# A change to a kernel

A Trainium2 kernel in raw Bass. Each change is traced through the code before it is run; then its result is given, and at the end why.

## The inputs

The reference program's inputs, by name, type and shape:

~~~text
x: float32 [12500, 256]
src: int32 [200000]
dst: int32 [200000]
L0_gnn_eps: float32 [1]
L0_gnn_W1: float32 [256, 512]
L0_gnn_b1: float32 [512]
L0_gnn_W2: float32 [512, 256]
L0_gnn_b2: float32 [256]
L0_gnn_gamma: float32 [256]
L0_gnn_beta: float32 [256]
L0_ffn_gate_w: float32 [256, 8]
L0_ffn_gate_b: float32 [8]
L0_ffn_w1: float32 [8, 256, 1024]
L0_ffn_b1: float32 [8, 1024]
L0_ffn_w2: float32 [8, 1024, 256]
L0_ffn_b2: float32 [8, 256]
~~~

## The kernel

This version passes the check below. Parts that the changes do not touch are left out, as marked.

~~~python
import math
from contextlib import ExitStack
from dataclasses import dataclass
import numpy as np
import concourse.bass as bass
from concourse import mybir
ALU = mybir.AluOpType
ACT = mybir.ActivationFunctionType
AX = mybir.AxisListType
RMAX = bass.bass_isa.ReduceOp.max
F32 = mybir.dt.float32
F16 = mybir.dt.float16
I32 = mybir.dt.int32
P = 128
N = 12500
D = 256
NE = 200000
NX = 8
F = 1024
CAP = -(-5 * N // (4 * NX))
# ... lines 21 to 24 left out
QT = 4
QN = QT * P
NQ = -(-N // QN)
NB = NQ * QT
# ... lines 29 to 37 left out
FIRST = tuple(sum(sum(tiles) for tiles in UNIT_TILES[:u]) for u in range(NU + 1))
HT = FIRST[NU]
# ... lines 40 to 49 left out
NG = -(-(ET - HT) // GT)
# ... lines 51 to 60 left out
SLOTS = QN * -(-CAP // QN)
SG = SLOTS // QN
ROW = D + 12
R5 = 5
# ... lines 65 to 67 left out
assert NQ % R5 == 0 and D == 2 * P and PAD_DST >= N
assert EP % PT == 0 and HT % PT == 0 and HI * P >= N and KEY <= 2 * D
MIX = 4
PIECES = 2
TILES, MIXED = {}, {}
# ... lines 73 to 85 left out
ORDER = sorted(AT, key=lambda q: AT[q]) + [NQ - 1]
assert sorted(ORDER) == list(range(NQ)) and PIECES * RG * MIX * XK == HI - HI % XK
# ... lines 88 to 98 left out
def walk(engine, stages, count, ring):
    def step(s):
        for stage, lag in stages:
            if 0 <= s - lag < count:
                stage(s - lag, (s - lag) % ring, (s - lag) // ring)
    for s in range(ring):
        step(s)
    with engine.Fori(1, count // ring - 1) as it:
        for j in range(ring):
            for stage, lag in stages:
                stage(it * ring + j - lag, (j - lag) % ring, it if j >= lag else it - 1)
    for s in range(count - ring, count + max(lag for _, lag in stages)):
        step(s)
def wait_count(engine, sem, value, register, step=1):
    if isinstance(value, int):
        engine.wait_ge(sem, value)
    else:
        engine.wait_ge(sem, register)
        engine.reg_add(register, register, step)
def counter(engine, name, start):
    register = engine.alloc_register(name)
    engine.reg_mov(register, start)
    return register
def at(q, n=1):
    return bass.ds(q * n, n)
def kernel_program(nc, x, src, dst, src_tail, dst_tail, eps, W1, b1, W2, b2, gamma, beta, gate_w, gate_b,
                   w1, xb1, w2, xb2, out):
    table = nc.dram_tensor("table", (P, NB, 2 * D), F16, kind="Internal").ap()
    rows_of = nc.dram_tensor("rows_of", (P, EP), I32, kind="Internal").ap()
    targets = nc.dram_tensor("targets", (P, EP), I32, kind="Internal").ap()
    buf = nc.dram_tensor("slot_rows", (NX * SLOTS, ROW), F32, kind="Internal").ap()
    with ExitStack() as whole:
# ... lines 131 to 137 left out
        halves = Halves(keep("halves", [P, 4, 2, DK * F], F16), keep("b1_two", [P, 2, FC], F32),
                        keep("tile_words", [1, NX // 2], I32))
        with ExitStack() as gnn:
            def hold(name, shape, dt):
                return gnn.enter_context(nc.sbuf_tensor(name, shape, dt))
            nodes = hold("nodes", [P, NQ, QT * D], F32)
            stats = hold("stats", [P, DK, NQ * 6], F32)
            gam = hold("gam", [P, DK], F32)
            bet = hold("bet", [P, DK], F32)
            with ExitStack() as edges:
                def lend(name, shape, dt):
                    return edges.enter_context(nc.sbuf_tensor(name, shape, dt))
                words, cols = halves.lend(I32, NG), halves.lend(I32, HG)
                plan = Plan(
                    cold=lend("cold", [P, NG * GT], F32), key=lend("key", [P, HT], F32), low=lend("low", [P, HT], F32),
                    words=words, cols=cols,
                    unit=lend("unit", [P, NU], I32), least=lend("least", [P, NG], F32),
                    above=lend("above", [P, NG], F32), below=lend("below", [P, NG], F32),
                    upper=lend("upper", [P, NU], F32), lower=lend("lower", [P, NU], F32),
                    general=lend("general", [P, 1], I32), base=lend("base", [P, NB], F32),
# ... lines 158 to 163 left out
                with ExitStack() as signals:
                    norm = stage_norm(nc, signals, x, src, dst, src_tail, dst_tail, eps, b1, b2, gamma, beta, table,
# ... lines 166 to 168 left out
                    stage_edges(nc, norm, halves, table, rows_of, targets, buf, ident, nodes, plan, stats, w1f, w2f, W1, W2, W1s,
# ... lines 170 to 223 left out
def stage_norm(nc, signals, x, src, dst, src_tail, dst_tail, eps, b1, b2, gamma, beta, table, rows_of, targets,
               ident, epsc, nodes, plan, halves, w1f, w2f, W1s, W2s, b1s, b2s, gam, bet):
    with ExitStack() as ctx:
        def sb(name, shape, dt):
            return ctx.enter_context(nc.sbuf_tensor(name, shape, dt))
        def sem(name):
            return signals.enter_context(nc.semaphore(name))
        xin = flat32(plan.counts).bitcast(F32)[:, 0:R5 * QT * D].rearrange("p (r t d) -> p r t d", r=R5, t=QT)
        src_all = flat32(w1f).bitcast(I32)[:, 0:EP]
        dsti = flat32(w2f).bitcast(I32)[:, 0:EP]
        ranges_of = flat32(w1f).bitcast(I32)[:, EP:EP + NP]
# ... lines 235 to 240 left out
        row_no = halves.lend(I32, EP)
# ... lines 242 to 247 left out
        block = rest[:, HT:HT + 2 * NP].bitcast(I32).rearrange("p (a n) -> p a n", a=2)
        block8 = rest[:, HT + 2 * NP:HT + 2 * NP + 2 * NG].rearrange("p (a n) -> p a n", a=2)
        hot_min = flat32(W2s)[:, 0:HT]
        bound = flat32(W2s)[:, HT:HT + NG]
        gmin = flat32(W1s)[:, 0:HG]
        gmini = flat32(W1s).bitcast(I32)[:, HG:2 * HG]
        spans = flat32(W1s)[:, 2 * HG:2 * HG + NG]
        spani = flat32(W1s).bitcast(I32)[:, 2 * HG + NG:2 * HG + 2 * NG]
        blocki = flat32(W2s).bitcast(I32)[:, HT + NG:HT + 3 * NG].rearrange("p (a g) -> p a g", a=2)
# ... lines 257 to 264 left out
        turnf = sb("n_turnf", [P, NU], I32)
# ... lines 266 to 275 left out
        def norm_sync(sp):
            def load(q, j, rnd):
                if not (isinstance(rnd, int) and rnd == 0):
                    sp.wait_ge(s_xn, q - R5 + 1)
                if isinstance(q, int) and q == NQ - 1:
                    sp.dma_start(xin[:, j, 0, :], x[q * QN:q * QN + P, :]).then_inc(s_x[j], 16)
                    sp.dma_start(xin[0:N - q * QN - P, j, 1, :], x[q * QN + P:N, :]).then_inc(s_x[j], 16)
# ... lines 283 to 289 left out
            for q in range(2):
                load(q, q, 0)
# ... lines 292 to 296 left out
            for q in range(2, R5):
                load(q, q, 0)
            for it in range(1, NQ // R5 - 1):
                for j in range(R5):
                    store(it * R5 + j - R5, j, it - 1)
                    load(it * R5 + j, j, it)
# ... lines 303 to 306 left out
            for q in range(NQ - R5, NQ):
                store(q - R5, q % R5, q // R5 - 1)
                load(q, q % R5, q // R5)
            for q in range(NQ - R5, NQ):
                store(q, q % R5, q // R5)
            for j in range(R5):
                sp.wait_ge(s_tab[j], 16 * (NQ // R5))
            sp.wait_ge(s_kept, 32)
        def norm_gpsimd(pool):
# ... lines 316 to 320 left out
            for a, b, least in BOUNDS:
                nc.gpsimd.memset(bound[:, a:b], float(least)).then_inc(s_const, 1)
# ... lines 323 to 338 left out
        def norm_scalar(act):
# ... lines 340 to 358 left out
            normed = counter(act, "n_normed", R5)
            walk(act, [(std, 0), (parts, 1)], NQ, R5)
            act.wait_ge(s_w, 64)
        def norm_vector(dve):
# ... lines 363 to 365 left out
            stat_seen = counter(dve, "n_stat_seen", R5 + 1)
# ... lines 367 to 374 left out
            def stat(q, j, rnd):
                if isinstance(q, int) and q == NQ - 1:
# ... lines 377 to 386 left out
            def norm(q, j, rnd):
# ... lines 388 to 398 left out
            def extremes():
# ... lines 400 to 402 left out
                for tiles, a, b in ((ends[:, hot_to], 0, HT // PT), (plan.cold[:, :], HT // PT, NP)):
                    by_four = tiles.rearrange("p (g t) -> p g t", t=PT)
# ... lines 405 to 409 left out
                dve.sem_inc(s_ends, 1)
            def sources():
# ... lines 412 to 419 left out
                dve.sem_inc(s_rows, 1)
                then(nc.vector.scalar_tensor_tensor(out=kone, in0=high, scalar=float(TW), in1=ends[:, hot_to],
                                                    op0=ALU.mult, op1=ALU.add))
            def windows():
# ... lines 424 to 446 left out
                then(nc.vector.tensor_tensor(wrong[3], block8[:, 0, :], bound, ALU.add))
# ... lines 448 to 493 left out
            def columns():
# ... lines 495 to 509 left out
            walk(dve, [(stat, 0), (norm, 1), (low, 2), (ranges, 0)], NQ, R5)
            windows()
            words()
            columns()
            dve.wait_ge(s_rng, link[0])
            dve.sem_inc(s_plan, 1)
        return Norm(norm_sync, norm_gpsimd, norm_scalar, norm_vector, s_tab, s_kept, s_lo, s_self, s_plan, s_id)
def stage_edges(nc, norm, halves, table, rows_of, targets, buf, ident, nodes, plan, stats, w1f, w2f, W1, W2, W1s, W2s, b1s,
                b2s):
    with ExitStack() as ctx:
        def sb(name, shape, dt):
            return ctx.enter_context(nc.sbuf_tensor(name, shape, dt))
        def psum(name, shape, dt):
            return ctx.enter_context(nc.psum_tensor(name, shape, dt))
        def sem(name):
            return ctx.enter_context(nc.semaphore(name))
        OR = 6
        BANKS = 4
        LAST = P * -(-(N - (NQ - 1) * QN) // P)
# ... lines 529 to 534 left out
        ranges_of = flat32(w1f).bitcast(I32)[:, EP:EP + NP]
        counts = plan.counts
        got = halves.lend(F16, RG, GT, 2 * D)
        idx = halves.lend(I32, RG, GT)
# ... lines 539 to 545 left out
        some = sb("e_some", [P, 2, PT], I32)
# ... lines 547 to 549 left out
        product = tally[:, BANKS - 1, :]
# ... lines 551 to 571 left out
        def ring_at(shift):
            return bass.ds(nc.s_assert_within(shift, 0, P - 1, skip_runtime_bounds_check_because="a remainder"), P)
# ... lines 574 to 579 left out
        def tiles_at(n, r):
            tiles = TILES.get(n, ())
            parts = (0, 0, 1, 2) if n in SPREAD or n == 0 else (0, 1, 2, 3)
            return tiles[len(tiles) * parts[r] // parts[RG]:len(tiles) * parts[r + 1] // parts[RG]]
# ... lines 584 to 594 left out
        with nc.Block() as block:
            @block.sync
            def _(sp):
                norm.sync(sp)
                def indices(n, r):
                    first = n * (RG * GT) + (HT + r * GT)
                    sp.dma_start(idx[:, r, :], rows_of[:, bass.ds(first, GT)]).then_inc(s_idx[r], 16)
                for r in range(RG):
                    indices(0, r)
                sp.wait_ge(norm.s_plan, 1)
# ... lines 605 to 630 left out
            def _(pool):
                norm.gpsimd(pool)
                pool.wait_ge(norm.s_kept, 32)
                nc.gpsimd.memset(zero[:, :], 0.0).then_inc(s_zero, 1)
                def gather(r):
                    for t in range(GT):
                        pool.indirect_dma_start(
                            got[:, r, t, :], None, table.rearrange("p h d -> (p h) d"),
                            bass.IndirectOffsetOnAxis(ap=idx[:, r, t:t + 1], axis=0)).then_inc(s_got[r], 16)
# ... lines 640 to 642 left out
                pinned = counter(pool, "pinned", 32)
                pool.wait_ge(norm.s_plan, 1)
                with pool.If(general_rounds(pool) > 0):
                    with pool.Fori(0, general_rounds(pool)):
                        pool.wait_ge(s_pin, pinned)
                        pool.reg_add(pinned, pinned, 32)
                        for t in range(PT):
                            pool.indirect_dma_start(
                                some_rows[:, t, :], None, table.rearrange("p h d -> (p h) d"),
                                bass.IndirectOffsetOnAxis(ap=some[:, 0, t:t + 1], axis=0)).then_inc(s_pgot, 16)
                    pool.wait_ge(s_zero, 1)
                done = counter(pool, "done", 2)
                free = counter(pool, "free", 1)
                have = counter(pool, "have", 32)
                with pool.Fori(0, SINGLE // RG):
                    for r in range(RG):
                        pool.wait_ge(s_idx[r], have)
                        pool.wait_ge(s_sum, done)
                        pool.reg_add(done, done, 1)
                        gather(r)
                    pool.reg_add(have, have, 16)
                with pool.Fori(0, NG // RG - SINGLE // RG - 1):
                    for r in range(RG):
                        pool.wait_ge(s_idx[r], have)
                        pool.wait_ge(s_free, free)
                        pool.reg_add(free, free, 1)
                        gather(r)
                    pool.reg_add(have, have, 16)
# ... lines 671 to 675 left out
            def _(pe):
                turn = counter(pe, "turn", 1)
                pe.sem_inc(s_pfree, 1)
                pe.wait_ge(s_init, 1)
                pe.wait_ge(norm.s_plan, 1)
                pe.wait_ge(norm.s_id, 2)
                with pe.If(general_rounds(pe) > 0):
                    with pe.Fori(0, general_rounds(pe)) as g:
                        first, end_ = block_range(pe, pe.value_load(ranges_of[0:1, at(g)], min_val=0, max_val=1 << 14))
                        pe.wait_ge(s_pgot, g * (16 * PT) + 16 * PT)
                        with pe.Fori(first, end_):
                            pe.wait_ge(s_phot, turn)
                            pe.wait_ge(s_padd, turn)
                            pe.reg_add(turn, turn, 1)
# ... lines 690 to 695 left out
                        pe.wait_ge(s_psum, pe.snap(pe.snap(turn) - 1))
                        pe.sem_inc(s_pfree, 1)
                    pe.reg_mov(turn, 1)
                pe.sem_inc(s_tile, OR)
                pe.sem_inc(s_used, 2)
# ... lines 701 to 712 left out
                def gathered(n, r):
# ... lines 714 to 716 left out
                    pe.reg_add(left, windows, 0)
                    with pe.Fori(0, left):
                        place = pe.snap(turn) % 2
                        pe.wait_ge(s_hot, turn)
                        pe.wait_ge(s_add, turn)
                        pe.reg_add(turn, turn, 1)
# ... lines 723 to 728 left out
                    pe.wait_ge(s_sum, turn)
                    pe.sem_inc(s_free, 1)
# ... lines 731 to 736 left out
                def piece(number):
# ... lines 738 to 741 left out
                    for k in range(width):
                        ins = nc.tensor.matmul(product, counts[:, k0 + k, 0:P], part[:, number % 2, k, :],
# ... lines 744 to 769 left out
                pe.reg_mov(turn, SINGLE + 1)
# ... lines 771 to 783 left out
                quad(NQ - 1, LAST)
            @block.scalar
            def _(act):
                norm.scalar(act)
                act.wait_ge(norm.s_lo, NQ)
                act.wait_ge(norm.s_self, 1)
# ... lines 790 to 813 left out
                act.wait_ge(norm.s_plan, 1)
# ... lines 815 to 823 left out
                quad(NQ - 1, LAST)
            @block.vector
            def _(dve):
                norm.vector(dve)
                turn = counter(dve, "turn", 1)
                last = counter(dve, "last", 0)
                nc.vector.memset(sums[:, :, :], 0.0).then_inc(s_init, 1)
                dve.wait_ge(s_init, 1)
                for q in range(OWN, NQ):
                    nc.vector.tensor_scalar(nodes[:, q, :], nodes[:, q, :], plan.selfs[:, 0:1], None,
                                            ALU.mult).then_inc(s_own2, 1)
                dve.wait_ge(norm.s_kept, 32)
                dve.wait_ge(s_own, OWN)
                dve.wait_ge(s_own2, NQ - OWN)
                def one_hot(rows, number, place, tiles, s_made):
                    nc.vector.tensor_scalar(rel[:, place, 0:tiles], rows, plan.base[:, block_no(number)], None,
                                            ALU.subtract).then_inc(s_made, 1)
                    dve.wait_ge(s_made, turn)
                    for t in range(tiles):
# ... lines 843 to 849 left out
                dve.sem_inc(s_padd, 1)
                with dve.If(general_rounds(dve) > 0):
                    with dve.Fori(0, general_rounds(dve)) as g:
# ... lines 853 to 856 left out
                        with dve.Fori(first, end_) as number:
                            one_hot(somef[:, :], dve.snap(number), 0, PT, s_prel).then_inc(s_phot, 1)
                            dve.wait_ge(s_psum, turn)
                            dve.wait_ge(s_padd, turn)
                            add_sums(0, dve.snap(number)).then_inc(s_padd, 1)
                            dve.reg_add(turn, turn, 1)
                    dve.wait_ge(s_padd, turn)
                    nc.vector.memset(sums[:, 0, 0:D], 0.0).then_inc(s_cleared, 1)
                    dve.wait_ge(s_cleared, 1)
                    dve.reg_mov(turn, 1)
                dve.sem_inc(s_sum, 1)
                dve.sem_inc(s_add, 1)
                dve.reg_mov(turn, SINGLE + 1)
                last_group = counter(dve, "last_group", SINGLE - 1)
# ... lines 871 to 878 left out
                def gathered_once(number):
# ... lines 880 to 892 left out
                    dve.reg_mov(last, dve.snap(word % P))
                def gathered(n, r):
# ... lines 895 to 898 left out
                    with dve.Fori(0, windows) as window:
                        place = dve.snap(dve.snap(turn) % 2)
# ... lines 901 to 903 left out
                        dve.wait_ge(s_rel, turn)
# ... lines 905 to 908 left out
                        dve.wait_ge(s_sum, turn)
                        dve.wait_ge(s_add, turn)
                        add_window(dve.snap(1 - place), group_no(dve.snap(last_group))).then_inc(s_add, 1)
                        dve.reg_mov(last, dve.snap(block + window))
                        dve.reg_mov(last_group, group)
                        dve.reg_add(turn, turn, 1)
# ... lines 915 to 924 left out
                def count(group):
# ... lines 926 to 930 left out
                    place = counts[:, :, bass.ds(column, TW)]
# ... lines 932 to 948 left out
                def spread(u, turns):
                    first = dve.snap(dve.value_load(plan.unit[0:1, u:u + 1], min_val=0, max_val=N) // P)
# ... lines 951 to 970 left out
                for n in range(NIT):
                    if n in MIXED and MIXED[n][1] == 0:
                        fold(MIXED[n][0])
                    for r in range(RG):
# ... lines 975 to 980 left out
                        if n in SPREAD and r == 0:
                            spread(SPREAD[n], n * RG + 2 if n * RG < SINGLE else turn)
                        for q in quads_at(n, r):
                            quad(q, n * RG + r + 2 if n * RG < SINGLE else turn)
                dve.wait_ge(s_sum, turn)
                dve.wait_ge(s_add, turn)
                then(add_window(dve.snap(dve.snap(dve.snap(turn) + 1) % 2), group_no(dve.snap(last_group))))
                quad(NQ - 1, turn)
                measure(NQ - 1, N - (NQ - 1) * QN)
@dataclass
class Route:
# ... lines 992 to 997 left out
    s_scat: object
# ... lines 999 to 1006 left out
def stage_route(nc, signals, x, gate_w, gate_b, buf, out, ident, epsc, nodes, stats, gam, bet, w1, xb1, w2, w1f, w2f,
                b1f, halves):
    with ExitStack() as ctx:
        def sb(name, shape, dt):
            return ctx.enter_context(nc.sbuf_tensor(name, shape, dt))
        def psum(name, shape, dt):
            return ctx.enter_context(nc.psum_tensor(name, shape, dt))
        def sem(name):
            return signals.enter_context(nc.semaphore(name))
# ... lines 1016 to 1050 left out
        tiles = sb("r_tiles", [1, 2, NX], I32)
        pad = sb("r_pad", [P, NB], F32)
        offset = sb("r_offset", [P, NB], F32)
        slots = sb("r_slots", [P, R5, QT], I32)
# ... lines 1055 to 1064 left out
        s_scat = [sem(f"r_scat{j}") for j in range(R5)]
# ... lines 1066 to 1071 left out
        def route_sync(sp):
# ... lines 1073 to 1075 left out
            def load(q, j, rnd):
                if not (isinstance(rnd, int) and rnd == 0):
                    sp.wait_ge(s_x2, q - R5 + 1)
                if isinstance(q, int) and q == NQ - 1:
                    sp.dma_start(xin[:, j, 0, :], x[q * QN:q * QN + P, :]).then_inc(s_x[j], 16)
                    sp.dma_start(xin[0:N - q * QN - P, j, 1, :], x[q * QN + P:N, :]).then_inc(s_x[j], 16)
# ... lines 1082 to 1084 left out
            def store(q, j, rnd):
                sp.wait_ge(s_x2, q + 1)
                if isinstance(q, int) and q == NQ - 1:
                    sp.dma_start(out[q * QN:q * QN + P, :], row[:, j, 0, 0:D]).then_inc(s_out[j], 16)
                    sp.dma_start(out[q * QN + P:N, :], row[0:N - q * QN - P, j, 1, 0:D]).then_inc(s_out[j], 16)
# ... lines 1090 to 1092 left out
            walk(sp, [(load, 0), (store, 3)], NQ, R5)
            for j in range(R5):
                sp.wait_ge(s_out[j], 16 * (NQ // R5) + (16 if j == (NQ - 1) % R5 else 0))
            for j in range(R5):
                sp.wait_ge(s_scat[j], 16 * QT * (NQ // R5))
        def route_gpsimd(pool):
# ... lines 1099 to 1108 left out
            bound = pool.to_reg(NX * SLOTS - 1)
            def scatter(q, j):
                pool.wait_ge(s_slot, q + 1)
                for t in range(QT):
                    pool.indirect_dma_start(
                        buf, bass.IndirectOffsetOnAxis(ap=slots[:, j, t:t + 1], axis=0), row[:, j, t, :], None,
                        bounds_check=bound, oob_is_err=False).then_inc(s_scat[j], 16)
            pool.wait_ge(s_rows, 1)
            for q in range(NQ):
                scatter(q, q % R5)
        def route_tensor(pe):
            def turn(q, j, rnd):
# ... lines 1121 to 1161 left out
            walk(pe, [(turn, 1), (counts, 4), (gate, 3), (turn_back, 2)], NQ, R5)
            pe.wait_ge(s_slot, NQ)
            nc.tensor.matmul(count[:, 0, :], ones[:, :], seen[:, NQ % R5, :], start=True, stop=True).then_inc(s_count, 1)
        def route_scalar(act):
# ... lines 1166 to 1170 left out
            def norm(q, j, rnd):
# ... lines 1172 to 1189 left out
            def columns(q, j, rnd):
# ... lines 1191 to 1194 left out
            walk(act, [(columns, 3), (rows, 2), (norm, 0), (std, 1)], NQ, R5)
# ... lines 1196 to 1198 left out
        def route_vector(dve):
# ... lines 1200 to 1215 left out
            nc.vector.tensor_scalar(pad[:, :], node1[:, :], float(N), SKIP, ALU.is_gt,
# ... lines 1217 to 1222 left out
            stat_seen = counter(dve, "r_stat_seen", R5)
            def add(q, j, rnd):
                dve.wait_ge(s_turn, q + 1)
                if isinstance(q, int) and q == NQ - 1:
# ... lines 1227 to 1229 left out
                if not (isinstance(rnd, int) and rnd == 0):
                    dve.wait_ge(s_out[j], rnd * 16)
                    dve.wait_ge(s_scat[j], rnd * (16 * QT))
# ... lines 1233 to 1242 left out
            def low_columns(q, j, rnd):
# ... lines 1244 to 1247 left out
            def norm(q, j, rnd):
# ... lines 1249 to 1319 left out
                placed(p, 2, nc.vector.tensor_reduce(pos[:, :], mine[:, :, :], AX.X, ALU.add))
                placed(p, 2)
                placed(p, 3, nc.vector.scalar_tensor_tensor(out=slot[:, :], in0=best[:, :], scalar=-float(SLOTS),
                                                            in1=pos[:, :], op0=ALU.mult, op1=ALU.add))
                placed(p, 4, nc.vector.tensor_scalar(over[:, :], pos[:, :], float(CAP), SKIP, ALU.is_gt, ALU.mult))
                placed(p, 4)
                placed(p, 5, nc.vector.tensor_tensor(slot2[:, :], slot[:, :], over[:, :], ALU.add))
                placed(p, 6, nc.vector.tensor_scalar(row[:, i, :, D + 2], node1[:, at(p, QT)], 1.0, None, ALU.mult))
                placed(p, 6)
                nc.vector.tensor_tensor(slots[:, i, :], slot2[:, :], offset[:, at(p, QT)],
                                        ALU.add).then_inc(s_slot, 1)
            walk(dve, [(low_columns, 3), (add, 1), (route, 3), (norm, 1)], NQ, R5)
            last_slots(NQ - 1, (NQ - 1) % R5)
            dve.wait_ge(s_count, NQ + 1)
            nc.vector.tensor_scalar(tiles[:, 0, :], count[0:1, 0, :], float(CAP), float(P - 1), ALU.min,
                                    ALU.add).then_inc(s_tiles, 1)
            dve.wait_ge(s_tiles, 1)
            nc.vector.tensor_scalar(tiles[:, 1, :], tiles[:, 0, :], 7, None, ALU.arith_shift_right).then_inc(s_tiles, 1)
# ... lines 1338 to 1343 stand in the diff
                                           in1=halves.w1h[:, 0, :, :], op0=ALU.mult, op1=ALU.subtract)
            nc.vector.scalar_tensor_tensor(out=halves.w2l[:, 0, :, :], in0=w2f[:, :, :], scalar=W_SCALE,
                                           in1=halves.w2h[:, 0, :, :], op0=ALU.mult, op1=ALU.subtract).then_inc(s_split, 1)
        return Route(route_sync, route_gpsimd, route_tensor, route_scalar, route_vector, s_out, s_scat, s_whi, s_split,
                     s_tiles)
def stage_experts(nc, route, buf, w1, xb1, w2, xb2, out, ident, w1f, w2f, b1f, halves):
    with ExitStack() as ctx:
        def sb(name, shape, dt):
            return ctx.enter_context(nc.sbuf_tensor(name, shape, dt))
        def psum(name, shape, dt):
            return ctx.enter_context(nc.psum_tensor(name, shape, dt))
        def sem(name):
            return ctx.enter_context(nc.semaphore(name))
        NS = NX * SG
        R8 = 2 * SG
        RR = 4
        RW = R8
        MB = 4
        GUARD, META = 6, 5
        w1h, w1l, w2h, w2l, b1s, words = halves.w1h, halves.w1l, halves.w2h, halves.w2l, halves.b1, halves.words
        b2s = sb("x_b2s", [P, 2, D], F32)
        row = sb("x_row", [P, RW, QT, ROW], F32)
        xn = sb("x_xn", [P, QT, D], F32)
        xTh = sb("x_xTh", [P, 2, DK, QN], F16)
        xTl = sb("x_xTl", [P, 2, DK, QN], F16)
        midf = sb("x_midf", [P, MB, QN], F32)
        midh = sb("x_midh", [P, 2, FC, QN], F16)
        midl = sb("x_midl", [P, 2, FC, QN], F16)
        ex = sb("x_ex", [P, QT, NX], F32)
        tot = sb("x_tot", [P, QT], F32)
        prob = sb("x_prob", [P, RW, QT], F32)
        gone = sb("x_gone", [P, QT], F32)
        nodei = sb("x_nodei", [P, RW, QT], I32)
        share = sb("x_share", [P, RW, QT], F32)
        b2p = sb("x_b2p", [P, 2, QT, D], F32)
        y = sb("x_y", [P, QT, D], F32)
        up1 = sb("x_up1", [P, QT, D], F32)
# ... lines 1381 to 1393 stand in the diff
            sem("x_down_s"), sem("x_exp"), sem("x_meta"), sem("x_yv"), sem("x_res_s"))
        def expert(j, rnd):
            return rnd * 2 + j // SG
        def tile_counts(engine):
            word = engine.alloc_register("round_word")
            engine.wait_ge(s_tiles, 3)
            def take(s, j, rnd):
                if j == 0:
                    engine.reg_mov(word, engine.value_load(words[0:1, at(rnd)], min_val=0, max_val=1023))
            def branch(own, j, work, skip, steps=1):
                if j == 0:
                    engine.reg_mov(own, word)
                used = engine.snap(engine.snap(own) % 32) if j < SG else engine.snap(engine.snap(own) // 32)
                base = j % SG * QT
                def between(low, high):
                    if high - low == 1:
                        return work(high * QT // steps) if high else skip()
                    middle = (low + high + 1) // 2
                    with engine.If(used > base + (middle - 1) * QT // steps):
                        between(middle, high)
                    with engine.Else():
                        between(low, middle)
                between(-1, steps)
            return take, branch
        with nc.Block() as block:
            @block.sync
            def _(sp):
                route.sync(sp)
                def weights(s, j, rnd):
                    e = expert(j, rnd)
                    if j % SG or (isinstance(s, int) and e + 1 >= NX):
                        return
                    if isinstance(s, int) and e == 0:
                        sp.wait_ge(s_split, 1)
                    else:
                        sp.wait_ge(s_res, e * SG)
                    fetch(e + 1, (j // SG + 1) % 2)
                def fetch(e, h):
                    load_expert(sp, nc, w1, xb1, w2, w1f, w2f, b1f, e, s_w)
                    bias(e, h)
                def bias(e, h):
                    sp.dma_start(b2s[:, h, :], xb2[at(e), :].broadcast_to((P, D))).then_inc(s_w, 16)
                def load(s, j, rnd):
                    if not (isinstance(s, int) and s < RW):
                        sp.wait_ge(s_res, s - RW + 1)
# ... lines 1439 to 1449 stand in the diff
                bound = pool.to_reg(N - 1)
                def low_hidden(s, j, rnd):
                    def work(tiles):
                        cols = slice(0, tiles * P)
                        if not (isinstance(s, int) and s < 2):
                            pool.wait_ge(s_down, s - 1)
                        for c in range(FC):
                            pool.wait_ge(s_mid, s * FC + c + 1)
                            nc.gpsimd.tensor_tensor(midl[:, j % 2, c, cols], midf[:, c % MB, cols], midh[:, j % 2, c, cols],
                                                    ALU.subtract).then_inc(s_mlo, 1)
                    def skip():
                        if not (isinstance(s, int) and s == 0):
                            pool.wait_ge(s_mlo, s * FC)
                        pool.sem_inc(s_mlo, FC)
                    branch(lows, j, work, skip, 2)
                def scatter(s, j, rnd):
                    def work(tiles):
# ... lines 1467 to 1489 stand in the diff
                take, branch = tile_counts(pe)
                ups = pe.alloc_register("ups_word")
                downs = pe.alloc_register("downs_word")
                def turn(s, j, rnd):
                    pe.wait_ge(s_xn, s + 1)
                    if not (isinstance(s, int) and s == 0):
                        pe.wait_ge(s_xlo, s)
                    for k in range(DK):
                        for t in range(QT):
                            ins = nc.tensor.transpose(turned[:, k, t * P:(t + 1) * P],
                                                      xn[:, t, k * P:(k + 1) * P], ident[:, :])
                    ins.then_inc(s_turn, 1)
                def product_up(s, j, rnd):
                    h = j // SG
                    def work(tiles):
                        pe.wait_ge(s_split, expert(j, rnd) + 1)
                        pe.wait_ge(s_xlo, s + 1)
                        for c in range(FC):
# ... lines 1508 to 1511 left out
                            for n, (w, x, k) in enumerate(passes):
                                ins = nc.tensor.matmul(up[:, c % MB, 0:tiles * P], w[:, h, k, cols],
                                                       x[:, j % 2, k, 0:tiles * P],
                                                       start=(n == 0), stop=(n == len(passes) - 1))
                            ins.then_inc(s_up, 1)
                    def skip():
                        if not (isinstance(s, int) and s == 0):
                            pe.wait_ge(s_up, s * FC)
                        pe.sem_inc(s_up, FC)
                    branch(ups, j, work, skip, QT)
                def product_down(s, j, rnd):
                    h = j // SG
                    def work(tiles):
                        pe.wait_ge(s_mlo, s * FC + FC)
                        if not (isinstance(s, int) and s == 0):
                            pe.wait_ge(s_yv, (s - 1) * GUARD + 1)
                        for t in range(tiles):
                            rows = slice(t * P, (t + 1) * P)
                            passes = [(m, w, k) for k in range(FC)
                                      for m, w in ((midh, w2h), (midh, w2l), (midl, w2h))]
                            for n, (m, w, k) in enumerate(passes):
                                ins = nc.tensor.matmul(down[:, t, :], m[:, j % 2, k, rows], w[:, h, k, :],
                                                       start=(n == 0), stop=(n == len(passes) - 1))
                        ins.then_inc(s_down, 1)
                    def skip():
                        if not (isinstance(s, int) and s == 0):
# ... lines 1538 to 1544 stand in the diff
                take, branch = tile_counts(act)
                mids = act.alloc_register("mids_word")
                def columns(s, j, rnd):
                    act.wait_ge(s_turn, s + 1)
                    if not (isinstance(s, int) and s < 2):
                        act.wait_ge(s_up, s * FC - FC)
                    nc.scalar.activation(xTh[:, j % 2, :, :], turned[:, :, :], ACT.Identity,
                                         scale=X_SCALE).then_inc(s_xT, 1)
                def expo(s, j, rnd):
                    act.wait_ge(s_row[j], rnd * 16 + 16)
                    if not (isinstance(s, int) and s == 0):
                        act.wait_ge(s_meta, s * META)
                    nc.scalar.activation(ex[:, :, :], row[:, j, :, D + 4:ROW], ACT.Exp).then_inc(s_exp, 1)
                def hidden(s, j, rnd):
                    h = j // SG
                    def work(tiles):
                        cols = slice(0, tiles * P)
                        if not (isinstance(s, int) and s < 2):
# ... lines 1563 to 1574 left out
                        if not (isinstance(s, int) and s < 2):
                            act.wait_ge(s_yv, (s - 2) * GUARD + 1)
                        for t in range(QT):
                            ins = nc.scalar.activation(b2p[:, j % 2, t, :], b2s[:, h, :], ACT.Identity,
                                                       scale=prob[:, j, t:t + 1])
                        ins.then_inc(s_b2p, 1)
                    def skip():
                        if not (isinstance(s, int) and s == 0):
                            act.wait_ge(s_mid, s * FC)
                            act.wait_ge(s_b2p, s)
                        act.sem_inc(s_mid, FC)
                        act.sem_inc(s_b2p, 1)
                    branch(mids, j, work, skip, 2)
                def split(s, j, rnd):
                    e = expert(j, rnd) + 1
                    if j % SG or (isinstance(s, int) and e >= NX):
                        return
                    if not (isinstance(s, int) and e == 1):
                        act.wait_ge(s_down, (e - 1) * SG)
                    high_weights(e, (j // SG + 1) % 2)
                def high_weights(e, h):
                    act.wait_ge(s_w, e * 64 + 16)
# ... lines 1597 to 1603 stand in the diff
                take, branch = tile_counts(dve)
                ends = dve.alloc_register("ends_word")
                firsts = dve.alloc_register("firsts_word")
                def norm(s, j, rnd):
                    dve.wait_ge(s_row[j], rnd * 16 + 16)
                    if not (isinstance(s, int) and s == 0):
                        dve.wait_ge(s_turn, s)
                    for t in range(QT):
                        ins = nc.vector.tensor_scalar(xn[:, t, :], row[:, j, t, 0:D], row[:, j, t, D:D + 1],
                                                      row[:, j, t, D + 1:D + 2], ALU.mult, ALU.add)
                    ins.then_inc(s_xn, 1)
                def split(s, j, rnd):
                    e = expert(j, rnd) + 1
                    if j % SG or (isinstance(s, int) and e >= NX):
                        return
                    low_weights(e, (j // SG + 1) % 2)
                def low_weights(e, h):
                    dve.wait_ge(s_whi, e + 1)
                    nc.vector.tensor_scalar(b1s[:, h, :], b1f[:, :], MID_SCALE, None, ALU.mult)
                    nc.vector.scalar_tensor_tensor(out=w1l[:, h, :, :], in0=w1f[:, :, :], scalar=W_SCALE,
                                                   in1=w1h[:, h, :, :], op0=ALU.mult, op1=ALU.subtract)
                    nc.vector.scalar_tensor_tensor(out=w2l[:, h, :, :], in0=w2f[:, :, :], scalar=W_SCALE,
                                                   in1=w2h[:, h, :, :], op0=ALU.mult, op1=ALU.subtract
                                                   ).then_inc(s_split, 1)
                def low_columns(s, j, rnd):
                    dve.wait_ge(s_xT, s + 1)
                    nc.vector.scalar_tensor_tensor(out=xTl[:, j % 2, :, :], in0=turned[:, :, :], scalar=X_SCALE,
                                                   in1=xTh[:, j % 2, :, :], op0=ALU.mult, op1=ALU.subtract
                                                   ).then_inc(s_xlo, 1)
# ... lines 1633 to 1639 stand in the diff
                    dve.wait_ge(s_meta, s * META + 2)
                    nc.vector.reciprocal(prob[:, j, :], tot[:, :]).then_inc(s_meta, 1)
                    nc.vector.scalar_tensor_tensor(out=nodei[:, j, :], in0=row[:, j, :, D + 2], scalar=-1.0,
                                                   in1=gone[:, :], op0=ALU.add, op1=ALU.add).then_inc(s_meta, 1)
# ... lines 1644 to 1651 stand in the diff
                        dve.wait_ge(s_b2p, s + 1)
                        if not (isinstance(s, int) and s == 0):
                            dve.wait_ge(s_res, s)
                        for t in range(tiles):
                            ins = nc.vector.scalar_tensor_tensor(out=y[:, t, :], in0=down[:, t, :], scalar=share[:, j, t:t + 1],
                                                                 in1=b2p[:, j % 2, t, :], op0=ALU.mult, op1=ALU.add)
                        ins.then_inc(s_yv, 1)
                    def skip():
                        if not (isinstance(s, int) and s == 0):
                            dve.wait_ge(s_yv, s * GUARD)
                        dve.sem_inc(s_yv, 1)
                    branch(firsts, j, work, skip)
                def finish(s, j, rnd):
                    r = j % RR
                    def then(k, ins):
                        ins.then_inc(s_yv, 1)
                        dve.wait_ge(s_yv, s * GUARD + k)
# ... lines 1669 to 1675 stand in the diff
                        then(4, nc.vector.tensor_scalar(fine[:, some, :], y[:, some, :], 0.0, 0.0, ALU.mult, ALU.is_equal))
                        nc.vector.tensor_tensor(up1[:, some, :], up1[:, some, :], dn1[:, some, :], ALU.add).then_inc(s_yv, 1)
# ... lines 1678 to 1696 stand in the diff
    from concourse.bass_utils import run_bass_kernel_spmd
    def edge_tiles(a):
        a = np.asarray(a)
        return np.ascontiguousarray(a[:EFULL * P].reshape(EFULL, P).T), np.ascontiguousarray(a[EFULL * P:, None])
    src_full, src_tail = edge_tiles(src)
    dst_full, dst_tail = edge_tiles(dst)
    arrays = {
        "x": x, "src": src_full, "dst": dst_full, "src_tail": src_tail, "dst_tail": dst_tail, "eps": L0_gnn_eps,
        "W1": L0_gnn_W1, "b1": L0_gnn_b1, "W2": L0_gnn_W2, "b2": L0_gnn_b2, "gamma": L0_gnn_gamma,
        "beta": L0_gnn_beta, "gate_w": L0_ffn_gate_w, "gate_b": L0_ffn_gate_b, "w1": L0_ffn_w1, "xb1": L0_ffn_b1,
        "w2": L0_ffn_w2, "xb2": L0_ffn_b2,
    }
    nc = bacc.Bacc("TRN2", target_bir_lowering=False, num_devices=1)
    ins, aps = {}, {}
    for name, a in arrays.items():
        a = np.ascontiguousarray(a)
        ins[f"in_{name}"] = a
        aps[name] = nc.dram_tensor(f"in_{name}", a.shape, mybir.dt.from_np(a.dtype), kind="ExternalInput").ap()
    out = nc.dram_tensor("out", (N, D), F32, kind="ExternalOutput").ap()
    kernel_program(nc, out=out, **aps)
    return run_bass_kernel_spmd(nc, [ins], core_ids=[0]).results[0]["out"]
~~~

## The check

Each version is built for the chip and then run in the instruction-level simulator with its race detector on. The run must end, and the outputs must be finite and agree with the reference within bounds. A version can fail by a data race, a semaphore race, a deadlock, NaN or inf, wrong values, a read of memory that it has not written, or a refusal by the build. The simulator fills memory that was never written with NaN and refuses most reads of bytes that still belong to an earlier tile.

## Change 1, to the kernel above

~~~diff
--- before.py
+++ after.py
@@ -1338,6 +1338,8 @@
             dve.wait_ge(s_tiles, 2)
             nc.vector.scalar_tensor_tensor(out=halves.words[:, :], in0=tiles[:, 1, 1:NX:2], scalar=32.0,
                                            in1=tiles[:, 1, 0:NX:2], op0=ALU.mult, op1=ALU.add).then_inc(s_tiles, 1)
+            for j in range(R5):
+                dve.wait_ge(s_scat[j], 16 * QT * (NQ // R5))
             dve.wait_ge(s_whi, 1)
             nc.vector.tensor_scalar(halves.b1[:, 0, :], b1f[:, :], MID_SCALE, None, ALU.mult)
             nc.vector.scalar_tensor_tensor(out=halves.w1l[:, 0, :, :], in0=w1f[:, :, :], scalar=W_SCALE,
@@ -1381,13 +1383,13 @@
         dn1 = sb("x_dn1", [P, QT, D], F32)
         fine = sb("x_fine", [P, QT, D], I32)
         res = sb("x_res", [P, RR, QT, D], F32)
-        still = sb("x_still", [16, D], F32)
+        nowhere = sb("x_nowhere", [16, 1], I32)
         s_still, s_b2p = sem("x_still_s"), sem("x_b2p_s")
         turned = psum("x_turned", [P, DK, QN], F32)
         up = psum("x_up", [P, MB, QN], F32)
         down = psum("x_down", [P, QT, D], F32)
         s_row = [sem(f"x_row{j}") for j in range(RW)]
-        s_scat = [sem(f"x_scat{j}") for j in range(RW)]
+        s_scat, s_landed = sem("x_scat"), sem("x_landed")
         s_w, s_whi, s_split, s_tiles = sem("x_w"), route.s_whi, route.s_split, route.s_tiles
         s_xn, s_turn, s_xT, s_xlo, s_up, s_mid, s_mlo, s_down, s_exp, s_meta, s_yv, s_res = (
             sem("x_xn_s"), sem("x_turn"), sem("x_xT_s"), sem("x_xlo"), sem("x_up_s"), sem("x_mid_s"), sem("x_mlo"),
@@ -1439,11 +1441,11 @@
                     sp.dma_start(row[:, j, :, :],
                                  buf[at(s, QN), :].rearrange("(t p) d -> p t d", p=P)).then_inc(s_row[j], 16)
                 bias(0, 0)
-                walk(sp, [(load, 0), (weights, 4)], NS, R8)
+                walk(sp, [(load, 0), (weights, 3)], NS, R8)
             @block.gpsimd
             def _(pool):
                 route.gpsimd(pool)
-                ready = counter(pool, "x_ready", R8 + 1 - 4)
+                ready = counter(pool, "x_ready", R8 + 1 - 3)
                 take, branch = tile_counts(pool)
                 lows = pool.alloc_register("lows_word")
                 sent = pool.alloc_register("sent_word")
@@ -1467,23 +1469,24 @@
                         for t in range(tiles):
                             pool.indirect_dma_start(
                                 out, bass.IndirectOffsetOnAxis(ap=nodei[:, j, t:t + 1], axis=0),
-                                res[:, j % RR, t, :], None, bounds_check=bound, oob_is_err=False).then_inc(s_scat[j], 16)
-                        skip(tiles)
-                    def skip(tiles=0):
-                        for t in range(tiles, QT):
-                            pool.indirect_dma_start(
-                                out, bass.IndirectOffsetOnAxis(ap=nodei[0:16, j, t:t + 1], axis=0),
-                                still[:, :], None, bounds_check=bound, oob_is_err=False
-                            ).then_inc(s_scat[j], 16)
+                                res[:, j % RR, t, :], None, bounds_check=bound, oob_is_err=False).then_inc(s_scat, 16)
+                        pool.reg_add(sent_now, sent_now, 16 * QT)
                     wait_count(pool, s_res, s + 1, ready)
-                    branch(sent, j, work, skip)
+                    pool.wait_ge(s_scat, sent_now)
+                    pool.sem_inc(s_landed, 1)
+                    branch(sent, j, work, lambda: None)
                 pool.wait_ge(s_row[0], 16)
-                nc.gpsimd.memset(still[:, :], 0.0).then_inc(s_still, 1)
                 nc.gpsimd.memset(res[:, :, :, :], 0.0).then_inc(s_still, 1)
+                nc.gpsimd.memset(nowhere[:, :], N + 1).then_inc(s_still, 1)
                 pool.wait_ge(s_still, 2)
-                walk(pool, [(take, 0), (low_hidden, 2), (scatter, 4)], NS, R8)
-                for j in range(RW):
-                    pool.wait_ge(s_scat[j], 16 * QT * (NS // RW))
+                pool.indirect_dma_start(out, bass.IndirectOffsetOnAxis(ap=nowhere[:, :], axis=0), res[0:16, 0, 0, :], None,
+                                        bounds_check=bound, oob_is_err=False).then_inc(s_scat, 16)
+                pool.wait_ge(s_scat, 16)
+                pool.sem_inc(s_still, 1)
+                sent_now = counter(pool, "x_sent_now", 16)
+                walk(pool, [(take, 0), (low_hidden, 1), (scatter, 3)], NS, R8)
+                pool.wait_ge(s_scat, sent_now)
+                pool.sem_inc(s_landed, 1)
             @block.tensor
             def _(pe):
                 route.tensor(pe)
@@ -1538,7 +1541,7 @@
                             pe.wait_ge(s_down, s)
                         pe.sem_inc(s_down, 1)
                     branch(downs, j, work, skip, QT)
-                walk(pe, [(take, 0), (turn, 1), (product_up, 2), (product_down, 3)], NS, R8)
+                walk(pe, [(take, 0), (turn, 0), (product_up, 1), (product_down, 2)], NS, R8)
             @block.scalar
             def _(act):
                 route.scalar(act)
@@ -1597,7 +1600,7 @@
                     nc.scalar.activation(w1h[:, h, :, :], w1f[:, :, :], ACT.Identity, scale=W_SCALE)
                     nc.scalar.activation(w2h[:, h, :, :], w2f[:, :, :], ACT.Identity, scale=W_SCALE
                                          ).then_inc(s_whi, 1)
-                walk(act, [(take, 0), (expo, 0), (columns, 1), (hidden, 2), (split, 4)], NS, R8)
+                walk(act, [(take, 0), (expo, 0), (columns, 0), (hidden, 1), (split, 3)], NS, R8)
             @block.vector
             def _(dve):
                 route.vector(dve)
@@ -1633,7 +1636,7 @@
                 def meta(s, j, rnd):
                     dve.wait_ge(s_exp, s + 1)
                     if not (isinstance(s, int) and s < RW):
-                        dve.wait_ge(s_scat[j], rnd * (16 * QT))
+                        dve.wait_ge(s_landed, s - RW + 2)
                     nc.vector.tensor_reduce(tot[:, :], ex[:, :, :], AX.X, ALU.add).then_inc(s_meta, 1)
                     nc.vector.tensor_scalar(gone[:, :], row[:, j, :, D + 2], 0.5, SKIP, ALU.is_lt,
                                             ALU.mult).then_inc(s_meta, 1)
@@ -1644,8 +1647,8 @@
                     dve.wait_ge(s_meta, s * META + 3)
                     nc.vector.tensor_scalar(share[:, j, :], prob[:, j, :], 1.0 / (MID_SCALE * W_SCALE), None,
                                             ALU.mult).then_inc(s_meta, 1)
-                made_seen = counter(dve, "x_made_seen", (R8 - 4) * GUARD + 1)
-                guard_seen = counter(dve, "x_guard_seen", (R8 - 4) * GUARD + 5)
+                made_seen = counter(dve, "x_made_seen", (R8 - 3) * GUARD + 1)
+                guard_seen = counter(dve, "x_guard_seen", (R8 - 3) * GUARD + 5)
                 def product(s, j, rnd):
                     def work(tiles):
                         dve.wait_ge(s_down, s + 1)
@@ -1669,7 +1672,7 @@
                     def work(tiles):
                         some = slice(0, tiles)
                         if isinstance(s, int) and s < RR:
-                            dve.wait_ge(s_still, 2)
+                            dve.wait_ge(s_still, 3)
                         wait_count(dve, s_yv, s * GUARD + 1, made_seen, GUARD)
                         nc.vector.tensor_scalar(up1[:, some, :], y[:, some, :], 0.0, 1e4, ALU.is_gt, ALU.mult).then_inc(s_yv, 1)
                         nc.vector.tensor_scalar(dn1[:, some, :], y[:, some, :], 0.0, -1e4, ALU.is_lt, ALU.mult).then_inc(s_yv, 1)
@@ -1678,19 +1681,19 @@
                         wait_count(dve, s_yv, s * GUARD + 5, guard_seen, GUARD)
                         then(6, nc.vector.copy_predicated(up1[:, some, :], fine[:, some, :], y[:, some, :]))
                         if not (isinstance(s, int) and s < RR):
-                            dve.wait_ge(s_scat[(j - RR) % RW], (rnd + j // RR) * (16 * QT))
+                            dve.wait_ge(s_landed, s - RR + 2)
                         nc.vector.tensor_tensor(res[:, r, some, :], up1[:, some, :], row[:, j, some, 0:D],
                                                 ALU.add).then_inc(s_res, 1)
                     def skip():
+                        wait_count(dve, s_yv, s * GUARD + 1, made_seen, GUARD)
                         if not isinstance(s, int):
-                            dve.reg_add(made_seen, made_seen, GUARD)
                             dve.reg_add(guard_seen, guard_seen, GUARD)
                         if not (isinstance(s, int) and s == 0):
                             dve.wait_ge(s_res, s)
                         dve.sem_inc(s_yv, GUARD - 1)
                         dve.sem_inc(s_res, 1)
                     branch(ends, j, work, skip, 2)
-                walk(dve, [(take, 0), (product, 4), (low_columns, 1), (norm, 0), (meta, 0), (split, 5), (finish, 4)], NS, R8)
+                walk(dve, [(take, 0), (norm, 0), (meta, 0), (split, 4), (product, 3), (finish, 3), (low_columns, 0)], NS, R8)
 def kernel(x, src, dst, L0_gnn_eps, L0_gnn_W1, L0_gnn_b1, L0_gnn_W2, L0_gnn_b2, L0_gnn_gamma, L0_gnn_beta,
            L0_ffn_gate_w, L0_ffn_gate_b, L0_ffn_w1, L0_ffn_b1, L0_ffn_w2, L0_ffn_b2):
     import concourse.bacc as bacc
~~~

### Trace

1. The hunks, in order.
- Route vector: adds five waits `s_scat[j] >= 16*QT*(NQ//R5)` on the route's semaphores before the first weight split.
- Allocation: `still` goes, `nowhere` [16,1] I32 comes; the eight `s_scat[j]` become one `s_scat` plus `s_landed`.
- Sync walk: `weights` lag 4 to 3.
- Pool: `ready` starts at R8+1-3.
- Pool `scatter`: the padding DMAs from `still` are removed; `work` adds `16*QT` to `sent_now`; each trip waits on `s_scat >= sent_now` and raises `s_landed`; one dummy scatter opens the stage; lags become 1 and 3; the closing wait uses `sent_now`.
- PE walk lags 0, 1, 2; ScalarE walk lags 0, 0, 1, 3.
- `meta` and `finish` wait on `s_landed`; `made_seen` and `guard_seen` start at (R8-3)*GUARD+1 and +5; `s_still` wait 2 to 3; `skip` of `finish` waits through `wait_count`.
- Vector walk: new order and lags.

2. Constants. CAP = ceil(62500/32) = 1954. QN = 512, SLOTS = 2048, SG = 4, NS = 32, R8 = RW = 8, NQ = 25, R5 = 5. `walk` runs steps 0 to 7 with integers, steps 8 to 23 in `Fori(1, 3)`, and steps 24 onward with integers.

3. Route wait. Each `s_scat[j]` of the route gets 5 quads × 4 DMAs × 16 = 320, and the wait is 16·4·5 = 320. The last scatter needs `s_slot >= 25`, which `last_slots` raises earlier on the vector queue. The wait is met.

4. Prologue on Pool. `memset(res)` and `memset(nowhere, N+1)` raise `s_still` to 2, and `pool.wait_ge(s_still, 2)` precedes the dummy DMA, so `nowhere` and `res[0:16, 0, 0, :]` are written before the read. Index 12501 exceeds `bound` = 12499 with `oob_is_err=False`, so no row of `out` is written. `s_scat` reaches 16, then `s_still` goes to 3, which `finish` needs before writing `res`. The read of `res` ends before that write.

5. Register starts. In the loop, `scatter` at lag 3 first sees step 8, s = 5, and needs `s_res >= 6`; `ready` = 8+1-3 = 6. `finish` first sees s = 5: 5·6+1 = 31 and 5·6+5 = 35, equal to (8-3)·6+1 and +5. Both branches of `finish` advance each register by 6. The loop ends at s = 20, and integers take over at s = 21. All match.

6. `s_landed`. `scatter(s)` raises it to s+1 after waiting for the DMAs of scatters 0 to s-1. `finish(s)` overwrites `res[:, j % 4]`, last read by `scatter(s-4)`; its landing is announced in `scatter(s-3)` as value s-2 = s-RR+2. `meta(s)` overwrites `nodei[:, j]`, read by `scatter(s-8)`, announced as s-6 = s-RW+2. `scatter(s-3)` needs only `finish(s-3)`, which lies earlier on the vector queue. These counts hold provided `sent_now` equals what the DMAs deliver.

7. Does `sent_now` equal what the DMAs deliver? `work(tiles)` issues `for t in range(tiles)` DMAs of 16 each, then `pool.reg_add(sent_now, sent_now, 16 * QT)`, a fixed 64. The two agree only when `tiles` is always QT. The call is `branch(sent, j, work, lambda: None)` with no fourth argument, so `steps=1`. `between(-1, 1)`: middle = (−1+1+1)//2 = 0, test `used > base + (0-1)*4`. Under the test, `between(0, 1)` has high−low = 1 and calls `work(1*4//1)` = `work(4)`. Under Else, `between(-1, 0)` has high = 0 and calls the skip. So `work` is only ever built with 4 tiles: 4 × 16 = 64 delivered, 64 added. The skip issues nothing and adds nothing. The totals agree on every path.

8. The test in step 7 is `used > base - 4`, which looks one group too wide. With base = 0, 4, 8, 12 and `used` at most (1954+127)>>7 = 16, `work(4)` runs for the group after the last full one, and skip runs only when `used <= base - 4`. For `finish` with steps = 2, `between(-1, 2)`: middle = 1, test `used > base`; then `between(1, 2)` is `work(4)`. Else `between(-1, 1)`: middle 0, test `used > base - 2`, giving `between(0, 1)` = `work(2)`, else skip. So `scatter` can send four tiles where `finish` wrote two or none. Tiles past `used` hold empty slots; `gone` adds SKIP where `row[:, j, :, D+2] < 0.5`, and the bounds check drops them. The source `res` was set by the memset in step 4, so no unwritten byte is read. The zeroing of `buf` stands in lines left out.

9. Removed padding DMAs. In the skip case they wrote only dropped indices and raised `s_scat[j]`; their two waiters now use `s_landed`, raised outside the branch on every trip. The closing `wait_ge(s_scat, sent_now)` covers the last stores to `out`.

10. One semaphore for all scatters. The Trainium skill, "DMA: Bandwidth & Descriptors", warns that a wait on a shared semaphore can be filled by a later DMA. Here the wait for the full `sent_now` stands before the next four DMAs are issued, so every wait asks for all increments ever issued. No mix of increments can meet it early.

11. Word registers. `take(s)` replaces `word` at steps 8, 16, 24 as the first stage; `branch` copies it at j = 0, lag steps later. Lags 1 to 3 are below 8, so each copy gets the right round.

12. Deadlock at step s. Vector order: `norm(s)`, `meta(s)`, `split(s-4)`, `product(s-3)`, `finish(s-3)`, `low_columns(s)`. PE: `turn(s)` needs `norm(s)` and `low_columns(s-1)`; `product_up(s-1)` needs `low_columns(s-1)`; `product_down(s-2)` needs `product(s-3)` by `s_yv >= (s-3)*6+1`. `product(s-3)` needs `product_down(s-3)` from PE step s-1. `low_columns(s)` needs `columns(s)`, which needs `turn(s)` and `product_up(s-2)`, both ahead of `product_down(s-2)`. `meta(s)` needs `expo(s)`, first on ScalarE step s, behind `hidden(s-2)` which needs PE step s-1. No cycle appears.

13. Weights. `product_up(4)` at PE step 5 needs `s_split >= 2`, from vector `split(0)` at step 4, from ScalarE `split(0)` at step 3, from `weights(0)` at sync step 3. `weights(4)` at sync step 7 needs `s_res >= 4`, `finish(3)` at vector step 6, after `low_weights(1)` read `w1f` at step 4. `load(8)` needs `s_res >= 1`. ScalarE `split(4)` at step 7 waits on `s_down >= 4` before overwriting half 0. Relative lags between these stages are as before, each lowered by one.

14. New wait in `skip` of `finish`: `s_yv >= s*6+1` is raised by `product(s)` just before on either branch, and it orders the following `sem_inc(s_yv, 5)` behind that increment.

15. Weighing. The fixed `16 * QT` matches because `steps=1` builds only `work(4)`; the counters, `s_landed` values and stage order all close. The riskiest new access is the write of `res[:, r, some, :]` over rows still being scattered, closed by `dve.wait_ge(s_landed, s - RR + 2)` behind `pool.wait_ge(s_scat, sent_now)`. A pass is forecast.

Verdict before the run: it passes the check (chance of passing: 72 in 100).

### Result

The version passed the check. It also gave the right result on a Trainium2 chip.

## Why change 1 passed

A near version failed with a data race:

~~~text
RaceCondition: Single-core race (core 0)
WRITE(x_res) without proper synchronization with prior op READ(x_res) that updates x_scat to 16, but this WRITE only waited on x_scat >= 0. The prior op is SDMA packets on SWDGE queue 0 (qPoolDynamic) engines 0,1,2,3,4,5,6,7,8,9,10,11,12,13,14,15 (#1340 on engine 0).
Prior Instruction I-28657 :  PL DMACopy wait:S[x_still_s]>=2 out=[dt.float32@out_set:[[256, 12500], [1, 256]]] in=[dt.float32@x_res_set:[[4096, 16], [1, 256]], dt.int32@x_nowhere_set:[[1, 16], [1, 1]], R[Pool_val_12499_28651]] queue=qPoolDynamic mode=Copy oob_is_err=False cce_op=AluOpType.bypass single_packet=False ant_dge_precooked=False  update:S[x_scat]+=16
[cut]
~~~

From that version to this one:

~~~diff
--- before.py
+++ after.py
@@ -1473,8 +1473,7 @@
                         pool.reg_add(sent_now, sent_now, 16 * QT)
                     wait_count(pool, s_res, s + 1, ready)
-                    pool.reg_mov(sent_before, sent_now)
+                    pool.wait_ge(s_scat, sent_now)
+                    pool.sem_inc(s_landed, 1)
                     branch(sent, j, work, lambda: None)
-                    pool.wait_ge(s_scat, sent_before)
-                    pool.sem_inc(s_landed, 1)
                 pool.wait_ge(s_row[0], 16)
                 nc.gpsimd.memset(res[:, :, :, :], 0.0).then_inc(s_still, 1)
@@ -1483,6 +1482,7 @@
                 pool.indirect_dma_start(out, bass.IndirectOffsetOnAxis(ap=nowhere[:, :], axis=0), res[0:16, 0, 0, :], None,
                                         bounds_check=bound, oob_is_err=False).then_inc(s_scat, 16)
+                pool.wait_ge(s_scat, 16)
+                pool.sem_inc(s_still, 1)
                 sent_now = counter(pool, "x_sent_now", 16)
-                sent_before = counter(pool, "x_sent_before", 16)
                 walk(pool, [(take, 0), (low_hidden, 1), (scatter, 3)], NS, R8)
                 pool.wait_ge(s_scat, sent_now)
@@ -1673,5 +1673,5 @@
                         some = slice(0, tiles)
                         if isinstance(s, int) and s < RR:
-                            dve.wait_ge(s_still, 2)
+                            dve.wait_ge(s_still, 3)
                         wait_count(dve, s_yv, s * GUARD + 1, made_seen, GUARD)
                         nc.vector.tensor_scalar(up1[:, some, :], y[:, some, :], 0.0, 1e4, ALU.is_gt, ALU.mult).then_inc(s_yv, 1)
@@ -1686,6 +1686,6 @@
                                                 ALU.add).then_inc(s_res, 1)
                     def skip():
+                        wait_count(dve, s_yv, s * GUARD + 1, made_seen, GUARD)
                         if not isinstance(s, int):
-                            dve.reg_add(made_seen, made_seen, GUARD)
                             dve.reg_add(guard_seen, guard_seen, GUARD)
                         if not (isinstance(s, int) and s == 0):
~~~

The most exposed access is the first write of `res`. The new opening scatter reads `res[0:16, 0, 0, :]`. The first four `finish` trips (`s < RR`) skip `dve.wait_ge(s_landed, s - RR + 2)`, and `scatter` waits on `s_scat` only after `s_res`, so neither protects that write.

Three lines do. `pool.wait_ge(s_scat, 16)` waits for the DMA to complete, `pool.sem_inc(s_still, 1)` lifts `s_still` from 2 to 3, and `dve.wait_ge(s_still, 3)` holds `finish` until then.

The near version lacked the two Pool lines and waited for 2, which the two memsets alone supply. Its message names the read: I-28657, 16 rows of `x_res` indexed by `x_nowhere`, raising `x_scat` to 16. The write "only waited on x_scat >= 0". It is cut from the message and is likely the `tensor_tensor` into `res[:, r, some, :]` at s = 0.

The rule is that a compute engine's write over a DMA's source must be ordered after that DMA's completion, as a wait for its full increment does. The message reports a breach of it. The Trainium skill, "DMA: Bandwidth & Descriptors", agrees that the ordering a kernel author has is the completion semaphore, once its full increment has arrived.

The original kernel had no such scatter: its padding DMAs read `still`, written only by its memset. Index 12501 exceeds bound 12499, so the raced bytes are likely dropped on a chip (not run).

The trace in hindsight. The forecast was right. Step 4 decided it, chaining `s_scat` 16 to `s_still` 3 before the first write of `res`. Step 15 ranked the steady-state write riskier; the near version broke at the opening one.

Three steps are false, all harmlessly. Step 7, "no fourth argument": `lambda: None` is the fourth argument of that call; the one left out is the fifth, `steps`. Step 6, "needs only `finish(s-3)`": `scatter(s-3)` also waits for `sent_now` and stands behind `low_hidden(s-1)`, which needs `s_mid` and `s_down >= s-2`. Step 13, "each lowered by one": `load` stays at lag 0.

Steps 8 and 9 rested on the left-out zeroing of `buf`, step 12 on left-out waits in `hidden`, and step 12 omitted the `s_mlo` wait of `product_down`. For these inputs, the correct results settle the doubts over empty slots and deadlock.

To carry over. When a change adds a DMA ahead of a pipelined loop, even a dummy with dropped indices, check that the first trips that overwrite its source wait, directly or through a relayed semaphore, for its full increment of 16. Those trips often skip the steady-state wait.
